# A change to a kernel

A Trainium2 kernel in raw Bass. Each change is traced through the code before it is run; then its result is given, and at the end why.

## The kernel

This version passes the check below. Parts that the changes do not touch are left out, as marked.

~~~python
import concourse.bass as bass
from concourse import mybir
from concourse.alu_op_type import AluOpType as ALU
from contextlib import ExitStack
FP32 = mybir.dt.float32
FP16 = mybir.dt.float16
I32 = mybir.dt.int32
I16 = mybir.dt.int16
ACT = mybir.ActivationFunctionType
AX = mybir.AxisListType
RMAX = bass.bass_isa.ReduceOp.max
RADD = bass.bass_isa.ReduceOp.add
P = 128
def build(nc, x, cond, wcond, W1, b1, W2, b2, out):
    B, C, T = x.shape
    S = wcond.shape[0]
    H = W1.shape[0]
    ROWS = B * C
    R = 512
    NB = ROWS // R
    RT = R // P
    KT = T // P
    HT = H // P
    WCH = 4
    HC = HT // WCH
    LOADS = 8
    HL = HT // LOADS
    THRESHOLD, QMAX, EPS = 0.05, 7.0, 1e-8
    TOP = float(2 ** 14)
    TINY = float(2.0 ** -100)
    TINY0 = float(2.0 ** -55)
    EXPONENT = 0x7F800000
    MAGIC = 1.5 * 2 ** 23
    HB = 4
    BB = R // C
    HALF = BB // 2
    MASKED = 2
    COUNTS1 = {0: (0,), 1: (1, 2), 2: (3,)}
    AHEAD, EARLY = 3, 6
    AFTER = {0: [(1, 3)], 1: [(1, 4)], 2: [(1, 5)], 3: [(1, 6), (1, 7)], **{j: [(1, j + 4)] for j in range(4, 12)}}
    for j, more in {8: (0,), 9: (1,), 10: (2, 3), 11: (4,), 12: (5, 6), 13: (7, 8), 14: (9, 10), 15: (11,)}.items():
        AFTER[j] = AFTER.get(j, []) + [(2, n) for n in more]
    TURNED = 12
    ORDER = [(1, j) for j in range(AHEAD)] + [piece for j in range(HT) for piece in AFTER[j]] \
        + [(2, j) for j in range(TURNED, HT)]
    STORES = [1] * 8 + [2] * 6 + [1] * 2
    DIRECT = 2
    x_v = x.rearrange("b c t -> (b c) t").rearrange("(n p) t -> p n t", p=P)
    x_cbt = x.rearrange("b c t -> c b t")
    out_v = out.rearrange("b c t -> (b c) t").rearrange("(n p) t -> p n t", p=P)
# ... lines 51 to 54 left out
    with ctx:
        def sb(name, shape, dt):
            return ctx.enter_context(nc.sbuf_tensor(name, shape, dt))
        def pb(name, shape, dt):
            return ctx.enter_context(nc.psum_tensor(name, shape, dt))
        def sem(name):
            return ctx.enter_context(nc.semaphore(name))
        NY = NB - 2
        y = sb("y", [P, NY, RT, T], FP32)
        yx = sb("yx", [P, RT, T], FP32)
# ... lines 65 to 84 left out
        b1t = sb("b1t", [P, HT], FP32)
        st = sb("st", [P, 128], FP32)
        ymax = sb("ymax", [P, NB * RT], FP32)
        ALL = slice(0, 2)
        CUT = {0: [(slice(m, m + 1), slice(n, n + 1)) for m in (0, 1) for n in (0, 1)],
# ... lines 90 to 92 left out
        PIECES = [(b, m, n) for b in range(NB) for m, n in CUT.get(b, [(ALL, ALL)])]
        LAST_OF = {b: i for i, (b, _, _) in enumerate(PIECES)}
        BY_VECTOR = (0, 1, 3)
        def y_of(b):
            return y[:, b, :, :] if b < NY else (yx[:, :, :], psEnd[1])[b - NY]
        def y_piece(b, m, n):
            return (y_of(b) if b < NY else psEnd[b - NY]).rearrange("p (m n) t -> p m n t", m=2)[:, m, n, :]
        def q_piece(b, m, n):
            return y_piece(b, m, n).bitcast(I16).rearrange("p m n (t w) -> p m n t w", w=2)[:, :, :, :, 0]
        def x_piece(b, m, n):
            return xhalf[b][m.start] if b in xhalf else xtail[b][:, m, n, :]
# ... lines 104 to 106 left out
        def f16(ap):
            return ap.bitcast(FP16).rearrange("p s r t -> p (s r t)")
        w1abs = y[:, 0:4, :, :].rearrange("p s r t -> p (s r) t")
        w1s = y[:, 4:8, :, :].rearrange("p s r t -> p (s r) t")
        w2s = y[:, 8:12, :, :].rearrange("p s r t -> p (s r t)").rearrange("p (n h) -> p n h", n=RT)
        pos1 = f16(y[:, 12:14, :, :]).rearrange("p (j t) -> p j t", j=HT)
        mask1 = hsp[:, 0, :, :]
# ... lines 114 to 118 left out
        wdirect = ws[:, :, :, :].rearrange("p a b d -> p (a b d)").bitcast(FP32)\
            .rearrange("p (b r d) -> p b r d", b=DIRECT, d=C)
        ones_f, ramp, idf, wide_x = (yx[:, r, 0:P] for r in range(RT))
        wide_w, wide1, turned32 = (yx[:, r, P:2 * P] for r in range(3))
        cf = g[:, :, :]
        def place(ap):
            return ap.rearrange("p (m n t) -> p m n t", m=2, n=2)
# ... lines 126 to 137 left out
        APART = (6, 8, 9, 10, 11)
        XS = len(xtail)
# ... lines 140 to 142 left out
        def stat(n=1):
            s = [next(slots) for _ in range(n)]
            return st[:, s[0]:s[0] + n]
        wm1, wm2 = stat(LOADS), stat(RT)
        base, pcol, upper, pc64 = stat(), stat(), stat(), stat()
        m1, m1r, mxw0, mxw0r, bxw0, pxw0 = stat(), stat(), stat(2), stat(2), stat(2), stat(2)
        mx1, mx1r = stat(2), stat(2)
        mx2, mx2r = stat(), stat()
        dl1, nd1, dl2, nd2 = stat(), stat(), stat(), stat()
        rs1, rs1s, rs1r = stat(WCH), stat(), stat()
        n1, n1c, sm1, alpha1, alpha1p = stat(), stat(), stat(), stat(), stat()
# ... lines 154 to 157 left out
        n2, n2c, alpha2 = stat(), stat(), stat()
        pm, ms, mr = stat(KT), stat(2), stat(2)
        bc, pc, rc, s_c = stat(), stat(), stat(), stat()
        bh, bh2, ph, rh, s_h = stat(), stat(), stat(), stat(), stat()
        ascale, yscale = stat(), stat()
        ym, ymr, qs, qi = stat(), stat(), stat(), stat()
        magp, zero, first_gelu = stat(), stat(), stat()
        ps = pb("ps", [P, HB + 4, T], FP32)
        psH = ps[:, 0:HB, :]
        psC = ps[:, HB:HB + 2, :].rearrange("p i (k r) -> p (i k) r", k=KT // 2)
        psY = ps[:, HB + 2:, :]
        psCd = ps[:, HB:HB + 2, :].rearrange("p s (k r) -> p s k r", k=KT)
        psCd0 = psH[:, 0:2, :].rearrange("p s (k r) -> p s k r", k=KT)
        psN = ps[:, HB, :]
        psM = psY[:, 1, :].rearrange("p (q m) -> p q m", m=P)
        def direct(b, s):
            return [(xdirect[b][s * C:(s + 1) * C, 2 * h:2 * h + 2, :], x_cbt[:, bass.ds(b * BB + 4 * h + 2 * s, 2), :])
                    for h in range(2)]
        def rows_of_side(ap, half, s):
            first_row = (half * HALF + 2 * s) * C
            return ap[:, :, first_row:first_row + 2 * C]
        psEnd = [ps[:, 0:HB, :], ps[:, HB:, :]]
        cond_loaded, b1_loaded, b2_loaded = sem("cond_loaded"), sem("b1_loaded"), sem("b2_loaded")
        w1_loaded = [sem(f"w1_loaded{c}") for c in range(LOADS)]
        w2_loaded = [sem(f"w2_loaded{c}") for c in range(RT)]
        w_gathered = [sem("w_gathered0"), sem("w_gathered1")]
        pool_waited = sem("pool_waited")
        consts_made, idx_made, ids_made = sem("consts_made"), sem("idx_made"), sem("ids_made")
        b1_turned, zero_made = sem("b1_turned"), sem("zero_made")
        b1_ready, b1max_part, b1max_all = sem("b1_ready"), sem("b1max_part"), sem("b1max_all")
        wide_made, wide_turned = sem("wide_made"), sem("wide_turned")
        wd_gathered = [sem(f"wd_gathered{b}") for b in range(DIRECT)]
        c0_hi_made, c0_split = sem("c0_hi_made"), sem("c0_split")
        w1abs_made = sem("w1abs_made")
        relu_summed = sem("relu_summed")
        max2_part, max2_all = sem("max2_part"), sem("max2_all")
        sum1_part, sum1_all = sem("sum1_part"), sem("sum1_all")
        sum2_part, sum2_all = sem("sum2_part"), sem("sum2_all")
        delta1_ready = sem("delta1_ready")
        t1_made, t2_made = sem("t1_made"), sem("t2_made")
        w_turned, w_stored = sem("w_turned"), sem("w_stored")
        n1_counted, n2_counted = sem("n1_counted"), sem("n2_counted")
        n_read, n2_read = sem("n_read"), sem("n2_read")
        xd_loaded, xdirect_loaded = sem("xd_loaded"), sem("xdirect_loaded")
        xw_part, xw_all, xscale_ready = sem("xw_part"), sem("xw_all"), sem("xscale_ready")
        xhi_made, x_split = sem("xhi_made"), sem("x_split")
# ... lines 204 to 217 left out
        o_stored = sem("o_stored")
        block = ctx.enter_context(nc.Block())
        @block.sync
        def _(sp):
            def load_direct(b, sides):
                for s in sides:
                    for to, rows in direct(b, s):
                        sp.dma_start(to, rows).then_inc(xdirect_loaded, 16)
            def load_half(n, first_batch):
                for a in range(2):
                    sp.dma_start(xd[a * C:(a + 1) * C, :, :], x_cbt[:, bass.ds(first_batch, HALF), :])\
                        .then_inc(xd_loaded, 16)
            load_direct(0, (0,))
            for c in range(LOADS):
                sp.dma_start(w1s[:, c * HL:(c + 1) * HL, :], W1_v[:, c * HL:(c + 1) * HL, :]).then_inc(w1_loaded[c], 16)
            for n in range(RT):
                sp.dma_start(w2s[:, n, :], W2_v[:, n, :]).then_inc(w2_loaded[n], 16)
            sp.wait_ge(delta1_ready, 1)
            load_half(0, DIRECT * BB)
            sp.wait_ge(t1_made, HT // MASKED)
            sp.wait_ge(w1abs_made, LOADS)
            load_direct(1, (0, 1))
            with sp.Fori(1, 2 * (NB - DIRECT)) as n:
                sp.wait_ge(x_split, n)
                load_half(n, n * HALF + DIRECT * BB)
            def transfers(b, m, n):
                cut = [slice(i, i + 1) for i in range(m.start, m.stop)] if b in APART else [m]
                return [(slice(b * RT + 2 * c.start + n.start, b * RT + 2 * (c.stop - 1) + n.stop), x_piece(b, c, n), n) for c in cut]
            def rows_of(view, rows, n):
                return view[:, rows, :].rearrange("p (m n) t -> p m n t", n=n.stop - n.start)
            def load_tail(b):
                for rows, to, n in transfers(b, ALL, ALL):
                    sp.dma_start(to, rows_of(x_v, rows, n)).then_inc(xt_loaded[b], 16)
            def load_half_tail(b, h):
                m = slice(h, h + 1)
                sp.dma_start(x_piece(b, m, ALL), rows_of(x_v, slice(b * RT + 2 * h, b * RT + 2 * h + 2), ALL))\
                    .then_inc(xt_half_loaded[b][h], 16)
            sp.wait_ge(c_made, 2 * NB)
            load_tail(0)
            sp.wait_ge(h_summed, NB * HT - HT // 2)
            load_tail(1)
            sp.wait_ge(h_summed, NB * HT)
            for b in range(2, 4):
                load_tail(b)
            sp.wait_ge(y_moved, 1)
            sp.wait_ge(y_maxed, (NB - 1) * RT)
            load_tail(4)
            sp.wait_ge(h_split, NB * HT)
            load_tail(5)
            sp.wait_ge(quarters_used, 1)
            load_tail(6)
            sp.wait_ge(quarters_used, 2)
            load_tail(7)
            load_tail(8)
            sp.wait_ge(quarters_used, 3)
            load_tail(9)
            load_half_tail(10, 0)
            sp.wait_ge(eighth_used, 1)
            load_half_tail(10, 1)
            sp.wait_ge(y_summed, NB * RT)
            load_half_tail(11, 0)
            load_half_tail(11, 1)
            stores = 0
            for i, (b, m, n) in enumerate(PIECES):
                sp.wait_ge(o_made, i + 1)
                for rows, source, cols in transfers(b, m, n):
                    sp.dma_start(rows_of(out_v, rows, cols), source).then_inc(o_stored, 16)
                    stores += 1
                if i == LAST_OF[b] and b < NB - XS:
                    load_tail(b + XS)
            sp.wait_ge(o_stored, 16 * stores)
        @block.gpsimd
        def _(pool):
            def gather(b, columns):
                nc.gpsimd.tensor_copy(ids[:, :], columns).then_inc(ids_made, 1)
                pool.wait_ge(ids_made, b - DIRECT + 1)
                pool.sem_inc(pool_waited, 1)
                for j in range(BB):
                    nc.gpsimd.indirect_dma_start(
                        out=wg[:, j, :], out_offset=None, in_=w_rows[:, :],
                        in_offset=bass.IndirectOffsetOnAxis(ap=ids[:, j:j + 1], axis=0)).then_inc(w_gathered[j // HALF], 16)
            def gather_direct(b):
                for r in range(RT):
                    nc.gpsimd.indirect_dma_start(
                        out=wdirect[:, b, r, :], out_offset=None, in_=w_rows[:, :],
                        in_offset=bass.IndirectOffsetOnAxis(ap=idsd[:, b, r:r + 1], axis=0)).then_inc(wd_gathered[b], 16)
            pool.wait_ge(idx_made, 1)
            gather_direct(0)
            def all_max(part, count, out_ap, in_ap, all_sem):
                pool.wait_ge(part, count)
                pool.sem_inc(pool_waited, 1)
                nc.gpsimd.partition_all_reduce(out_ap, in_ap, P, RMAX).then_inc(all_sem, 1)
            def all_max_c(b):
                all_max(cmax_part, b, mr, ms, cmax_all)
            all_max(b1max_part, 1, mx1r[:, 1:2], mx1[:, 1:2], b1max_all)
            gather_direct(1)
            pool.wait_ge(sum1_part, 1)
            nc.gpsimd.partition_all_reduce(rs1r, rs1s, P, RADD).then_inc(sum1_all, 1)
            all_max(max2_part, 1, mx2r, mx2, max2_all)
            pool.wait_ge(sum2_part, 1)
            nc.gpsimd.partition_all_reduce(sum2r, sum2, P, RADD).then_inc(sum2_all, 1)
            def block_step(i, columns):
                all_max_c(i + 1)
                gather(i + 2, columns)
                for h in range(2):
                    all_max(xw_part, 2 * i + 1 + h, xwr, xw, xw_all)
            block_step(0, idx[:, 2 * BB:3 * BB])
            with pool.Fori(1, NB - 2) as i:
                pool.wait_ge(x_split, 2 * i)
                block_step(i, idx[:, bass.ds((i + 2) * BB, BB)])
            all_max_c(NB - 1)
            pool.wait_ge(ymax_part, 1)
            nc.gpsimd.partition_all_reduce(ymr, ym, P, RMAX).then_inc(ymax_all, 1)
        @block.tensor
        def _(pe):
            def condition(b, half):
                pe.wait_ge(x_split, 2 * (b - DIRECT) + half + 1)
                pe.wait_ge(c_copied, 2 * (b - 1) + half)
                for k in range(KT):
                    tk = slice(k * P, (k + 1) * P)
                    for j in range(HALF):
                        n = half * HALF + j
                        for a in range(2):
                            last = nc.tensor.matmul(psC[:, k, j * C:(j + 1) * C], xs[:, n, tk], ws[:, a, n, :],
                                                    start=(a == 0), stop=(a == 1))
                last.then_inc(c_made, 1)
            def condition_direct(b, half, bank):
                for k in range(KT):
                    for j in range(2):
                        for s in range(2):
                            side = slice(s * C, (s + 1) * C)
                            last = nc.tensor.matmul(bank[:, s, k, j * C:(j + 1) * C],
                                                    xdirect[b][side, 2 * half + j, k * P:(k + 1) * P],
                                                    wdirect[side, b, 2 * half + j, :], start=True, stop=True)
                last.then_inc(c_made, 1)
            def all_partitions(q, wide):
                nc.tensor.transpose(psM[:, q, :], wide, idf).then_inc(wide_turned, 1)
            def first(b, j, wait_bank=True, wait_c=True):
                if wait_bank:
                    pe.wait_ge(g_made, HT * b + j - HB + 1)
                for k in range(KT):
                    if wait_c and j == 0 and k % (KT // 2) == 0:
                        pe.wait_ge(c_split, 2 * (b - 1) + k // (KT // 2) + 1)
                    for a in range(2):
                        last = nc.tensor.matmul(psH[:, j % HB, :], T1T[:, k, j * P:(j + 1) * P], csp[:, a, k, :],
                                                start=(k == 0 and a == 0), stop=(k == KT - 1 and a == 1))
                last.then_inc(h_summed, 1)
            def second(b, r, wait_bank=True):
                if wait_bank:
                    pe.wait_ge(y_stored, RT * b + r - 1)
                for j in range(HT):
                    if r == 0:
                        pe.wait_ge(h_split, HT * b + j + 1)
                    for a in range(2):
                        last = nc.tensor.matmul(psY[:, r % 2, :], hsp[:, a, j, r * P:(r + 1) * P], T2T[:, j, :],
                                                start=(j == 0 and a == 0), stop=(j == HT - 1 and a == 1))
                last.then_inc(y_summed, 1)
            def count1(c):
                pe.wait_ge(t1_made, (c + 1) * HC // MASKED)
                for j in range(c * HC, (c + 1) * HC):
                    last = nc.tensor.matmul(psN, ones[:, :], mask1[:, j, :], start=(j == 0), stop=(j == HT - 1))
                if c == WCH - 1:
                    last.then_inc(n1_counted, 1)
            def count2():
                pe.wait_ge(t2_made, WCH)
                for n in range(RT):
                    for c in range(WCH):
                        hc = slice(c * T, (c + 1) * T)
                        nc.tensor.matmul(psN, ones[:, :], tern2[:, n, hc], start=(n == 0 and c == 0), stop=False)
                        last = nc.tensor.matmul(psN, twos[:, :], neg2[:, n, hc], start=False,
                                                stop=(n == RT - 1 and c == WCH - 1))
                last.then_inc(n2_counted, 1)
            def turn(n, pieces):
                if n >= 2:
                    pe.wait_ge(w_stored, n - 1)
                for q, piece in enumerate(pieces):
                    for m, (part, factor) in enumerate(piece):
                        last = nc.tensor.matmul(psY[:, n % 2, q * P:(q + 1) * P], part, factor[:, :],
                                                start=(m == 0), stop=(m == len(piece) - 1))
                last.then_inc(w_turned, 1)
            def turn1(j):
                pe.wait_ge(t1_made, j // MASKED + 1)
                tk = [slice(k * P, (k + 1) * P) for k in range(KT)]
                turn(ORDER.index((1, j)), [((pos1[:, j, t], ident2), (mask1[:, j, t], nident)) for t in tk])
            def turn2(j):
                pe.wait_ge(t2_made, j // HC + 1)
                turn(ORDER.index((2, j)), [((tern2[:, n, j * P:(j + 1) * P], ident),) for n in range(RT)])
            pe.wait_ge(consts_made, 1)
            pe.wait_ge(b1_loaded, 16)
            nc.tensor.transpose(psY[:, 0, 0:HT], b1r[:, :], idf[0:HT, 0:HT]).then_inc(b1_turned, 1)
            pe.wait_ge(wide_made, 1)
            all_partitions(0, wide_x)
            pe.wait_ge(wide_made, 2)
            all_partitions(1, wide_w)
            pe.wait_ge(xdirect_loaded, 64)
            pe.wait_ge(wd_gathered[0], 16 * RT)
            condition_direct(0, 0, psCd)
            condition_direct(0, 1, psCd0)
            pe.wait_ge(wide_made, 3)
            all_partitions(2, wide1)
            pe.wait_ge(b1_ready, 1)
            for j in range(AHEAD):
                turn1(j)
            pe.wait_ge(c0_split, 4)
            for j in range(HT):
                pe.wait_ge(w_stored, ORDER.index((1, j)) + 1)
                first(0, j, wait_bank=j >= HB, wait_c=False)
                for c in COUNTS1.get(j, ()):
                    count1(c)
                for weight, n in AFTER[j]:
                    turn1(n) if weight == 1 else turn2(n)
            for j in range(TURNED, HT):
                turn2(j)
            pe.wait_ge(n_read, 1)
            count2()
            pe.wait_ge(w_stored, 2 * HT)
            def block_step(i, first_block):
                if not first_block:
                    condition(i + 1, 0)
                second(i, 0, wait_bank=not first_block)
                if first_block:
                    pe.wait_ge(xdirect_loaded, 128)
                    pe.wait_ge(wd_gathered[1], 16 * RT)
                    pe.wait_ge(n2_read, 1)
                    condition_direct(1, 0, psCd)
                else:
                    condition(i + 1, 1)
                second(i, 1, wait_bank=not first_block)
                if first_block:
                    pe.wait_ge(c_copied, 1)
                    condition_direct(1, 1, psCd)
                for r in range(2, RT):
                    second(i, r)
# ... lines 451 to 453 left out
            with pe.Fori(1, NB - 1) as i:
                block_step(i, False)
            def last_second(r, j, last):
                for a in range(2):
                    ins = nc.tensor.matmul(psEnd[1][:, r, :], hsp[:, a, j, r * P:(r + 1) * P], T2T[:, j, :],
                                           start=(j == 0 and a == 0), stop=(last and a == 1))
                return ins
# ... lines 461 to 468 left out
            LATE = HT - 2
            def finish(r, from_j):
                for j in range(from_j, HT):
                    if r == 0:
                        pe.wait_ge(h_split, HT * (NB - 1) + j + 1)
                    ins = last_second(r, j, j == HT - 1)
                ins.then_inc(y_summed, 1)
            finish(0, 3 * HT // 4)
            finish(1, 3 * HT // 4)
            for r in (2, 3):
                for j in range(3 * HT // 4, LATE):
                    ins = last_second(r, j, False)
            ins.then_inc(eighth_used, 1)
            finish(2, LATE)
            finish(3, LATE)
        @block.scalar
        def _(act):
            act.dma_start(condb[:, :], cond.rearrange("(a b) -> a b", a=1).to_broadcast([P, B])).then_inc(cond_loaded, 16)
            for to, rows in direct(0, 1):
                act.dma_start(to, rows).then_inc(xdirect_loaded, 16)
            act.dma_start(b1r[:, :], b1.rearrange("(j p) -> j p", p=P)).then_inc(b1_loaded, 16)
            def copy_c(b, half):
                act.wait_ge(c_made, 2 * b + half + 1)
                rows = slice(half * HALF * C, (half + 1) * HALF * C)
                nc.scalar.activation(cf[:, :, rows], psC[:, :, :], ACT.Copy, scale=cinv[:, half:half + 1]).then_inc(c_copied, 1)
            def copy_c_direct(b, half):
                act.wait_ge(c_made, 2 * b + half + 1)
                nc.scalar.activation(rows_of_side(cf, half, 0), psCd[:, 0, :, :], ACT.Copy)
                nc.scalar.activation(rows_of_side(cf, half, 1), psCd[:, 1, :, :], ACT.Copy).then_inc(c_copied, 1)
            def high_c0(half, bank):
                act.wait_ge(cscale_ready, 1)
                act.wait_ge(c_made, half + 1)
                for s in range(2):
                    nc.scalar.activation(rows_of_side(csp[:, 0, :, :], half, s), bank[:, s, :, :], ACT.Copy, scale=s_c)\
                        .then_inc(c0_hi_made, 1)
            def high_x(n, half):
                act.wait_ge(xscale_ready, n + 1)
                js = slice(half * HALF, (half + 1) * HALF)
                nc.scalar.activation(xs[:, js, :], xd, ACT.Copy, scale=sxw[:, 0:1])
                nc.scalar.activation(ws[:, 0, js, :], wg[:, js, :], ACT.Copy, scale=sxw[:, 1:2]).then_inc(xhi_made, 1)
            def high_c(b):
                act.wait_ge(cscale_ready, b + 1)
                act.wait_ge(c_copied, 2 * b)
                for k in (slice(0, KT // 2), slice(KT // 2, KT)):
                    nc.scalar.activation(csp[:, 0, k, :], cf[:, k, :], ACT.Copy, scale=s_c).then_inc(chi_made, 1)
            def gelu(b, j, wait_slot=True):
                act.wait_ge(h_summed, HT * b + j + 1)
                if wait_slot:
                    act.wait_ge(h_split, HT * b + j - HB + 1)
                nc.scalar.activation(g[:, j % HB, :], psH[:, j % HB, :], ACT.Gelu, bias=b1t[:, j:j + 1],
                                     scale=ascale).then_inc(g_made, 1)
            def high_h(b, j):
                act.wait_ge(g_made, HT * b + j + 1)
                nc.scalar.activation(hsp[:, 0, j, :], g[:, j % HB, :], ACT.Copy, scale=s_h).then_inc(hhi_made, 1)
            def hidden(b, beside, wait_c=True):
                act.wait_ge(hscale_ready, b + 1)
                if wait_c:
                    act.wait_ge(c_split, 2 * b)
                for j in range(HT):
                    gelu(b, j, wait_slot=j >= HB)
                    if j:
                        high_h(b, j - 1)
                    beside(j)
                high_h(b, HT - 1)
            def store(n):
                weight, j = ORDER[n]
                act.wait_ge(w_turned, n + 1)
                if weight == 1:
                    nc.scalar.activation(T1T[:, :, j * P:(j + 1) * P],
                                         psY[:, n % 2, :].rearrange("p (k h) -> p k h", k=KT), ACT.Copy).then_inc(w_stored, 1)
                else:
                    nc.scalar.activation(T2T[:, j, :], psY[:, n % 2, :], ACT.Copy).then_inc(w_stored, 1)
            act.wait_ge(zero_made, 1)
            nc.scalar.activation(first_gelu, zero, ACT.Gelu)
            def absolute(c):
                act.wait_ge(w1_loaded[c], 16)
                nc.scalar.activation(w1abs[:, c * HL:(c + 1) * HL, :], w1s[:, c * HL:(c + 1) * HL, :], ACT.Abs)\
                    .then_inc(w1abs_made, 1)
            for c in range(5):
                absolute(c)
            high_c0(0, psCd)
            absolute(5)
            absolute(6)
            high_c0(1, psCd0)
            absolute(7)
            act.dma_start(b2b[:, :], b2.rearrange("(a n) -> a n", a=1).to_broadcast([P, T])).then_inc(b2_loaded, 16)
            act.wait_ge(delta1_ready, 1)
            act.wait_ge(w1abs_made, LOADS)
            def relu1(c):
                dump = T2T[:, c * HC:(c + 1) * HC, :]
                nc.scalar.activation(dump, w1abs[:, c * HC:(c + 1) * HC, :], ACT.Relu, bias=nd1,
                                     accum_out=rs1[:, c:c + 1]).then_inc(relu_summed, 1)
            relu1(0)
            store(0)
            store(1)
            relu1(1)
            store(2)
            relu1(2)
            store(3)
            relu1(3)
            act.wait_ge(relu_summed, WCH)
            for n in range(4, EARLY):
                store(n)
            def stores(j):
                done = EARLY + sum(STORES[:j])
                for n in range(done, done + STORES[j]):
                    store(n)
            hidden(0, stores, wait_c=False)
            for n in range(EARLY + sum(STORES), 2 * HT):
                store(n)
            act.wait_ge(h_split, HT)
            copy_c_direct(1, 0)
            def block_step(i, first_block=False, last=False):
                if not first_block:
                    act.wait_ge(h_split, HT * i + HT)
                    copy_c(i + 1, 0)
                copy_c_direct(1, 1) if first_block else copy_c(i + 1, 1)
                high_c(i + 1)
                if not last:
                    high_x(2 * i, 0)
                hidden(i + 1, lambda j: high_x(2 * i + 1, 1) if j == 5 and not last else None)
            block_step(0, first_block=True)
            with act.Fori(1, NB - 2) as i:
                block_step(i)
            block_step(NB - 2, last=True)
            act.wait_ge(y_stored, RT * (NB - 1))
            nc.scalar.activation(psEnd[0], yx[:, :, :], ACT.Copy).then_inc(y_moved, 1)
            act.wait_ge(q_ready, 1)
            act.wait_ge(y_moved, 1)
            for i, piece in enumerate(PIECES):
                if i not in BY_VECTOR:
                    nc.scalar.activation(y_piece(*piece), y_piece(*piece), ACT.Identity, scale=qi, bias=magp).then_inc(q_rounded, 1)
        @block.vector
        def _(dve):
            steps = [0]
            def link(ins):
                steps[0] += 1
                ins.then_inc(dve_step, 1)
                dve.wait_ge(dve_step, steps[0])
            def bits(ap):
                return ap.bitcast(I32)
            def max_c(b, lk):
                dve.wait_ge(c_copied, 2 * b)
                lk(nc.vector.tensor_reduce(pm, cf, AX.X, ALU.max, apply_absolute_value=True))
                nc.vector.tensor_reduce(ms[:, 0:1], pm, AX.X, ALU.max)
                nc.vector.tensor_reduce(ms[:, 1:2], pm, AX.X, ALU.add).then_inc(cmax_part, 1)
            def scale_c(b, lk):
                dve.wait_ge(cmax_all, b)
                lk(nc.vector.tensor_scalar(bc, mr[:, 0:1], TINY, None, ALU.max))
                lk(nc.vector.tensor_scalar(bits(pc), bits(bc), EXPONENT, None, ALU.bitwise_and))
                lk(nc.vector.reciprocal(rc, pc))
                nc.vector.tensor_scalar(s_c, rc, TOP, None, ALU.mult).then_inc(cscale_ready, 1)
            def scale_h(b, lk):
                lk(nc.vector.tensor_scalar(bh, mr[:, 1:2], alpha1p, mx1r[:, 1:2], ALU.mult, ALU.add))
                lk(nc.vector.tensor_scalar(bh2, bh, TINY, None, ALU.max))
                lk(nc.vector.tensor_scalar(bits(ph), bits(bh2), EXPONENT, None, ALU.bitwise_and))
                lk(nc.vector.reciprocal(rh, ph))
                nc.vector.tensor_scalar(s_h, rh, TOP, None, ALU.mult)
                nc.vector.tensor_scalar(ascale, pc, 1.0 / TOP, alpha1, ALU.mult, ALU.mult).then_inc(hscale_ready, 1)
            def low_c(b):
                dve.wait_ge(cscale_ready, b + 1)
                for h in range(2):
                    dve.wait_ge(chi_made, 2 * (b - 1) + h + 1)
                    k = slice(h * KT // 2, (h + 1) * KT // 2)
                    nc.vector.scalar_tensor_tensor(out=csp[:, 1, k, :].rearrange("p k r -> p (k r)"),
                                                   in0=cf[:, k, :].rearrange("p k r -> p (k r)"), scalar=s_c,
                                                   in1=csp[:, 0, k, :].rearrange("p k r -> p (k r)"),
                                                   op0=ALU.mult, op1=ALU.subtract).then_inc(c_split, 1)
            def low_h(b, j):
                dve.wait_ge(hhi_made, HT * b + j + 1)
                nc.vector.scalar_tensor_tensor(out=hsp[:, 1, j, :], in0=g[:, j % HB, :], scalar=s_h,
                                               in1=hsp[:, 0, j, :], op0=ALU.mult, op1=ALU.subtract).then_inc(h_split, 1)
            def store_y(b, r, tile_y, bank=None):
                dve.wait_ge(y_summed, RT * b + r + 1)
                nc.vector.scalar_tensor_tensor(out=tile_y, in0=psY[:, r % 2, :] if bank is None else bank, scalar=yscale, in1=b2b[:, :],
                                               op0=ALU.mult, op1=ALU.add).then_inc(y_stored, 1)
            def max_y(b, r, tile_y, slot, wait_last=True):
                dve.wait_ge(y_stored, RT * b + r + 1)
                if wait_last:
                    dve.wait_ge(y_maxed, RT * b + r)
                nc.vector.tensor_reduce(slot, tile_y, AX.X, ALU.max, apply_absolute_value=True).then_inc(y_maxed, 1)
            def ternary2(c):
                hc = slice(c * HC * P, (c + 1) * HC * P)
                link(nc.vector.tensor_scalar(neg2[:, :, hc], w2s[:, :, hc], nd2, None, ALU.is_lt))
                nc.vector.scalar_tensor_tensor(out=tern2[:, :, hc], in0=w2s[:, :, hc], scalar=dl2, in1=neg2[:, :, hc],
                                               op0=ALU.is_gt, op1=ALU.subtract).then_inc(t2_made, 1)
            def low_c0(half, s, bank):
                dve.wait_ge(c0_hi_made, 2 * half + s + 1)
                nc.vector.scalar_tensor_tensor(out=rows_of_side(csp[:, 1, :, :], half, s), in0=bank[:, s, :, :], scalar=s_c,
                                               in1=rows_of_side(csp[:, 0, :, :], half, s),
                                               op0=ALU.mult, op1=ALU.subtract).then_inc(c0_split, 1)
            def max_xw(n, half, b):
                dve.wait_ge(xd_loaded, 32 * n + 32)
                dve.wait_ge(w_gathered[half], 16 * HALF * (b - DIRECT) + 16 * HALF)
                js = slice(half * HALF, (half + 1) * HALF)
                nc.vector.tensor_reduce(xw[:, 0:1], xd, AX.XY, ALU.max, apply_absolute_value=True)
                nc.vector.tensor_reduce(xw[:, 1:2], wg[:, js, :], AX.XY, ALU.max, apply_absolute_value=True)\
                    .then_inc(xw_part, 1)
            def scale_xw(n, half, lk):
                dve.wait_ge(xw_all, n + 1)
                lk(nc.vector.tensor_scalar(bxw, xwr, TINY, None, ALU.max))
                lk(nc.vector.tensor_scalar(bits(pxw), bits(bxw), EXPONENT, None, ALU.bitwise_and))
                lk(nc.vector.reciprocal(rxw, pxw))
                nc.vector.tensor_scalar(sxw, rxw, TOP, None, ALU.mult).then_inc(xscale_ready, 1)
                lk(nc.vector.tensor_scalar(cinv[:, half:half + 1], pxw[:, 0:1], 1.0 / TOP, None, ALU.mult))
                lk(nc.vector.tensor_scalar(cinv[:, half:half + 1], cinv[:, half:half + 1], 1.0 / TOP, pxw[:, 1:2],
                                           ALU.mult, ALU.mult))
            def low_x(n, half):
                dve.wait_ge(xhi_made, n + 1)
                dve.wait_ge(xscale_ready, n + 1)
                js = slice(half * HALF, (half + 1) * HALF)
                def flat(ap):
                    return ap.rearrange("p b t -> p (b t)")
                low = flat(xs[C:P, js, :])
                nc.vector.scalar_tensor_tensor(out=low, in0=flat(xd[C:P, :, :]), scalar=sxw[C:P, 0:1], in1=low,
                                               op0=ALU.mult, op1=ALU.subtract)
                nc.vector.scalar_tensor_tensor(out=flat(ws[:, 1, js, :]), in0=flat(wg[:, js, :]), scalar=sxw[:, 1:2],
                                               in1=flat(ws[:, 0, js, :]), op0=ALU.mult, op1=ALU.subtract)\
                    .then_inc(x_split, 1)
# ... lines 688 to 700 left out
            link(nc.vector.tensor_tensor(idt, idt, condb[:, :], ALU.add))
            link(nc.vector.tensor_scalar(idt, idt, 0.0, float(S - 1), ALU.max, ALU.min))
            link(nc.vector.tensor_scalar(idx[:, :], idt, float(C), pc64, ALU.mult, ALU.add))
            by_side = idx[:, 0:DIRECT * BB].rearrange("p (g s j) -> p s g j", s=2, j=2)
            for s in range(2):
                side = slice(s * C, (s + 1) * C)
                last = nc.vector.tensor_copy(idsd[side, :, :].rearrange("p b (h j) -> p (b h) j", j=2), by_side[side, s, :, :])
            last.then_inc(idx_made, 1)
            nc.vector.tensor_scalar(idf, ramp, pcol, None, ALU.is_equal)
            nc.vector.memset(ones[:, :], 1.0)
            nc.vector.memset(twos[:, :], 2.0)
            nc.vector.tensor_scalar(ident[:, :], ramp, pcol, None, ALU.is_equal)
            nc.vector.tensor_scalar(ident2[:, :], ramp, pcol, 2.0, ALU.is_equal, ALU.mult)
            nc.vector.tensor_scalar(nident[:, :], ramp, pcol, -1.0, ALU.is_equal, ALU.mult).then_inc(consts_made, 1)
            def wide(to, column):
                nc.vector.tensor_scalar(to, ones_f, column, None, ALU.mult).then_inc(wide_made, 1)
            def max_w1(c):
                dve.wait_ge(w1_loaded[c], 16)
                return nc.vector.tensor_reduce(wm1[:, c:c + 1], w1s[:, c * HL:(c + 1) * HL, :], AX.XY, ALU.max,
                                               apply_absolute_value=True)
            dve.wait_ge(xdirect_loaded, 64)
            link(nc.vector.tensor_reduce(mxw0[:, 0:1], xdirect[0], AX.XY, ALU.max, apply_absolute_value=True))
            wide(wide_x, mxw0[:, 0:1])
            max_w1(0)
            dve.wait_ge(b1_turned, 1)
            nc.vector.tensor_copy(b1t[:, :], psY[:, 0, 0:HT]).then_inc(b1_ready, 1)
            dve.wait_ge(b1_ready, 1)
            nc.vector.tensor_reduce(mx1[:, 1:2], b1t[:, :], AX.X, ALU.max, apply_absolute_value=True).then_inc(b1max_part, 1)
            max_w1(1)
            dve.wait_ge(wd_gathered[0], 16 * RT)
            link(nc.vector.tensor_reduce(mxw0[:, 1:2], wdirect[:, 0, :, :], AX.XY, ALU.max, apply_absolute_value=True))
            wide(wide_w, mxw0[:, 1:2])
            max_w1(2)
            dve.wait_ge(wide_turned, 2)
            link(nc.vector.tensor_reduce(mxw0r, psM[:, 0:2, :], AX.X, ALU.max))
            link(nc.vector.tensor_scalar(bxw0, mxw0r, TINY0, None, ALU.max))
            link(nc.vector.tensor_scalar(bits(pxw0), bits(bxw0), EXPONENT, None, ALU.bitwise_and))
            link(nc.vector.tensor_scalar(pc, pxw0[:, 0:1], float(2 * C), pxw0[:, 1:2], ALU.mult, ALU.mult))
            link(nc.vector.reciprocal(rc, pc))
            nc.vector.tensor_scalar(s_c, rc, TOP, None, ALU.mult).then_inc(cscale_ready, 1)
            nc.vector.tensor_scalar(mr[:, 1:2], pc, float(2 * KT), None, ALU.mult)
            for c in range(3, LOADS):
                last = max_w1(c)
            link(last)
            link(nc.vector.tensor_reduce(m1, wm1, AX.X, ALU.max))
            wide(wide1, m1)
            dve.wait_ge(cscale_ready, 1)
            low_c0(0, 0, psCd)
            dve.wait_ge(wide_turned, 3)
            link(nc.vector.tensor_reduce(m1r, psM[:, 2, :], AX.X, ALU.max))
            nc.vector.tensor_scalar(dl1, m1r, THRESHOLD, None, ALU.mult)
            link(nc.vector.tensor_scalar(nd1, m1r, -THRESHOLD, None, ALU.mult))
            dve.sem_inc(delta1_ready, 1)
            def flat1(w, c):
                return w[:, c * MASKED:(c + 1) * MASKED, :].rearrange("p j t -> p (j t)")
            def masks1(c):
                nc.vector.tensor_scalar(flat1(mask1, c), flat1(w1abs, c), dl1, None, ALU.is_gt)
                nc.vector.tensor_scalar(flat1(pos1, c), flat1(w1s, c), dl1, None, ALU.is_gt).then_inc(t1_made, 1)
            dve.wait_ge(w1abs_made, LOADS)
            masks1(0)
            low_c0(0, 1, psCd)
            low_c0(1, 0, psCd0)
            low_c0(1, 1, psCd0)
            for c in range(1, HT // MASKED):
                masks1(c)
            def max_w2(n):
                dve.wait_ge(w2_loaded[n], 16)
                return nc.vector.tensor_reduce(wm2[:, n:n + 1], w2s[:, n, :], AX.X, ALU.max,
                                               apply_absolute_value=True)
            dve.wait_ge(relu_summed, WCH)
            nc.vector.tensor_reduce(rs1s, rs1, AX.X, ALU.add).then_inc(sum1_part, 1)
            dve.wait_ge(n1_counted, 1)
            nc.vector.tensor_reduce(n1, psN, AX.X, ALU.add).then_inc(n_read, 1)
            dve.wait_ge(n_read, 1)
            link(nc.vector.tensor_scalar(n1c, n1, 1.0, None, ALU.max))
            link(nc.vector.reciprocal(n1c, n1c))
            dve.wait_ge(sum1_all, 1)
            link(nc.vector.scalar_tensor_tensor(out=sm1, in0=n1, scalar=dl1, in1=rs1r, op0=ALU.mult, op1=ALU.add))
            link(nc.vector.tensor_scalar(alpha1, sm1, n1c, None, ALU.mult))
            link(nc.vector.tensor_scalar(alpha1p, alpha1, float(P), None, ALU.mult))
# ... lines 781 to 783 left out
            for n in range(RT):
                last = max_w2(n)
                if n >= 2:
                    low_h(0, n - 2)
            link(last)
            nc.vector.tensor_reduce(mx2, wm2, AX.X, ALU.max).then_inc(max2_part, 1)
            low_h(0, 2)
            dve.wait_ge(max2_all, 1)
# ... lines 792 to 799 left out
            for n in range(RT):
                link(nc.vector.scalar_tensor_tensor(out=dump_v, in0=w2s[:, n, :], scalar=1.0, in1=tern2[:, n, :],
                                                    op0=ALU.mult, op1=ALU.mult, accum_out=aw2[:, n:n + 1]))
                if n == 0:
                    dve.wait_ge(n2_counted, 1)
                    nc.vector.tensor_reduce(n2, psN, AX.X, ALU.add).then_inc(n2_read, 1)
            nc.vector.tensor_reduce(sum2, aw2, AX.X, ALU.add).then_inc(sum2_part, 1)
            dve.wait_ge(n2_read, 1)
            link(nc.vector.tensor_scalar(n2c, n2, 1.0, None, ALU.max))
# ... lines 809 to 842 left out
            def tiles_of(b):
                return lambda r: y_of(b)[:, r, :], lambda r: ymax[:, RT * b + r:RT * b + r + 1]
            block_step(0, *tiles_of(0), link, True)
            STEPS = 19
# ... lines 847 to 849 left out
                def lk(ins):
                    done[0] += 1
                    ins.then_inc(dve_step, 1)
                    dve.wait_ge(dve_step, STEPS * i + (start + done[0]))
# ... lines 854 to 862 left out
            dve.wait_ge(y_maxed, RT * NB)
            nc.vector.tensor_reduce(ym, ymax[:, :], AX.X, ALU.max).then_inc(ymax_part, 1)
            dve.wait_ge(ymax_all, 1)
            link(nc.vector.tensor_scalar(qs, ymr, 1.0 / QMAX, EPS, ALU.mult, ALU.add))
            nc.vector.reciprocal(qi, qs).then_inc(q_ready, 1)
            def rounded(i):
                nc.vector.tensor_scalar(y_piece(*PIECES[i]), y_piece(*PIECES[i]), qi, MAGIC, ALU.mult, ALU.add)\
                    .then_inc(q_rounded_vector, 1)
            def added(i):
                b = PIECES[i][0]
                if i in BY_VECTOR:
                    dve.wait_ge(q_rounded_vector, BY_VECTOR.index(i) + 1)
                else:
                    dve.wait_ge(q_rounded, i + 1 - sum(v < i for v in BY_VECTOR))
                if b in xhalf:
                    dve.wait_ge(xt_half_loaded[b][PIECES[i][1].start], 16)
                else:
                    dve.wait_ge(xt_loaded[b], 32 if b in APART else 16)
                nc.vector.scalar_tensor_tensor(out=x_piece(*PIECES[i]), in0=q_piece(*PIECES[i]), scalar=qs, in1=x_piece(*PIECES[i]),
                                               op0=ALU.mult, op1=ALU.add).then_inc(o_made, 1)
# ... lines 883 to 889 left out
_INS = ['x', 'itok_B_1_198', 'L0_cond_weights', 'L0_ffn_W1', 'L0_ffn_b1', 'L0_ffn_W2', 'L0_ffn_b2']
def kernel(**inputs):
# ... lines 892 to 898 left out
    for name in _INS:
        a = _np.ascontiguousarray(inputs[name])
        arrays[f"in_{name}"] = a
        args.append(nc.dram_tensor(f"in_{name}", a.shape, _mybir.dt.from_np(a.dtype), kind="ExternalInput").ap())
    out = nc.dram_tensor("out_0", arrays["in_x"].shape, FP32, kind="ExternalOutput").ap()
# ... lines 904 to 907 left out
~~~

## The check

Each version is built for the chip and then run in the instruction-level simulator with its race detector on. The run must end, and the outputs must be finite and agree with the reference within bounds. A version can fail by a data race, a semaphore race, a deadlock, NaN or inf, wrong values, a read of memory that it has not written, or a refusal by the build. The simulator fills memory that was never written with NaN and refuses most reads of bytes that still belong to an earlier tile.

## Change 1, to the kernel above

~~~diff
--- before.py
+++ after.py
@@ -35,7 +35,6 @@
     BB = R // C
     HALF = BB // 2
     MASKED = 2
-    COUNTS1 = {0: (0,), 1: (1, 2), 2: (3,)}
     AHEAD, EARLY = 3, 6
     AFTER = {0: [(1, 3)], 1: [(1, 4)], 2: [(1, 5)], 3: [(1, 6), (1, 7)], **{j: [(1, j + 4)] for j in range(4, 12)}}
     for j, more in {8: (0,), 9: (1,), 10: (2, 3), 11: (4,), 12: (5, 6), 13: (7, 8), 14: (9, 10), 15: (11,)}.items():
@@ -168,6 +167,7 @@
         psY = ps[:, HB + 2:, :]
         psCd = ps[:, HB:HB + 2, :].rearrange("p s (k r) -> p s k r", k=KT)
         psCd0 = psH[:, 0:2, :].rearrange("p s (k r) -> p s k r", k=KT)
+        psCd1 = psH[:, 2:4, :].rearrange("p s (k r) -> p s k r", k=KT)
         psN = ps[:, HB, :]
         psM = psY[:, 1, :].rearrange("p (q m) -> p q m", m=P)
         def direct(b, s):
@@ -185,7 +185,8 @@
         consts_made, idx_made, ids_made = sem("consts_made"), sem("idx_made"), sem("ids_made")
         b1_turned, zero_made = sem("b1_turned"), sem("zero_made")
         b1_ready, b1max_part, b1max_all = sem("b1_ready"), sem("b1max_part"), sem("b1max_all")
-        wide_made, wide_turned = sem("wide_made"), sem("wide_turned")
+        wide_made, wide_turned, wide_used = sem("wide_made"), sem("wide_turned"), sem("wide_used")
+        mask1_made = sem("mask1_made")
         wd_gathered = [sem(f"wd_gathered{b}") for b in range(DIRECT)]
         c0_hi_made, c0_split = sem("c0_hi_made"), sem("c0_split")
         w1abs_made = sem("w1abs_made")
@@ -227,9 +228,9 @@
                 for a in range(2):
                     sp.dma_start(xd[a * C:(a + 1) * C, :, :], x_cbt[:, bass.ds(first_batch, HALF), :])\
                         .then_inc(xd_loaded, 16)
-            load_direct(0, (0,))
             for c in range(LOADS):
                 sp.dma_start(w1s[:, c * HL:(c + 1) * HL, :], W1_v[:, c * HL:(c + 1) * HL, :]).then_inc(w1_loaded[c], 16)
+            load_direct(0, (0, 1))
             for n in range(RT):
                 sp.dma_start(w2s[:, n, :], W2_v[:, n, :]).then_inc(w2_loaded[n], 16)
             sp.wait_ge(delta1_ready, 1)
@@ -373,7 +374,7 @@
                                                 start=(j == 0 and a == 0), stop=(j == HT - 1 and a == 1))
                 last.then_inc(y_summed, 1)
             def count1(c):
-                pe.wait_ge(t1_made, (c + 1) * HC // MASKED)
+                pe.wait_ge(mask1_made, c + 1)
                 for j in range(c * HC, (c + 1) * HC):
                     last = nc.tensor.matmul(psN, ones[:, :], mask1[:, j, :], start=(j == 0), stop=(j == HT - 1))
                 if c == WCH - 1:
@@ -406,24 +407,27 @@
             pe.wait_ge(b1_loaded, 16)
             nc.tensor.transpose(psY[:, 0, 0:HT], b1r[:, :], idf[0:HT, 0:HT]).then_inc(b1_turned, 1)
             pe.wait_ge(wide_made, 1)
-            all_partitions(0, wide_x)
+            all_partitions(2, wide1)
+            pe.wait_ge(b1_ready, 1)
+            count1(0)
+            count1(1)
             pe.wait_ge(wide_made, 2)
             all_partitions(1, wide_w)
+            pe.wait_ge(wide_made, 3)
+            all_partitions(0, wide_x)
             pe.wait_ge(xdirect_loaded, 64)
             pe.wait_ge(wd_gathered[0], 16 * RT)
-            condition_direct(0, 0, psCd)
-            condition_direct(0, 1, psCd0)
-            pe.wait_ge(wide_made, 3)
-            all_partitions(2, wide1)
-            pe.wait_ge(b1_ready, 1)
+            condition_direct(0, 0, psCd0)
+            condition_direct(0, 1, psCd1)
+            count1(2)
+            count1(3)
+            pe.wait_ge(wide_used, 1)
             for j in range(AHEAD):
                 turn1(j)
             pe.wait_ge(c0_split, 4)
             for j in range(HT):
                 pe.wait_ge(w_stored, ORDER.index((1, j)) + 1)
                 first(0, j, wait_bank=j >= HB, wait_c=False)
-                for c in COUNTS1.get(j, ()):
-                    count1(c)
                 for weight, n in AFTER[j]:
                     turn1(n) if weight == 1 else turn2(n)
             for j in range(TURNED, HT):
@@ -484,8 +488,6 @@
         @block.scalar
         def _(act):
             act.dma_start(condb[:, :], cond.rearrange("(a b) -> a b", a=1).to_broadcast([P, B])).then_inc(cond_loaded, 16)
-            for to, rows in direct(0, 1):
-                act.dma_start(to, rows).then_inc(xdirect_loaded, 16)
             act.dma_start(b1r[:, :], b1.rearrange("(j p) -> j p", p=P)).then_inc(b1_loaded, 16)
             def copy_c(b, half):
                 act.wait_ge(c_made, 2 * b + half + 1)
@@ -544,13 +546,8 @@
                 act.wait_ge(w1_loaded[c], 16)
                 nc.scalar.activation(w1abs[:, c * HL:(c + 1) * HL, :], w1s[:, c * HL:(c + 1) * HL, :], ACT.Abs)\
                     .then_inc(w1abs_made, 1)
-            for c in range(5):
+            for c in range(LOADS):
                 absolute(c)
-            high_c0(0, psCd)
-            absolute(5)
-            absolute(6)
-            high_c0(1, psCd0)
-            absolute(7)
             act.dma_start(b2b[:, :], b2.rearrange("(a n) -> a n", a=1).to_broadcast([P, T])).then_inc(b2_loaded, 16)
             act.wait_ge(delta1_ready, 1)
             act.wait_ge(w1abs_made, LOADS)
@@ -559,13 +556,13 @@
                 nc.scalar.activation(dump, w1abs[:, c * HC:(c + 1) * HC, :], ACT.Relu, bias=nd1,
                                      accum_out=rs1[:, c:c + 1]).then_inc(relu_summed, 1)
             relu1(0)
-            store(0)
-            store(1)
             relu1(1)
-            store(2)
             relu1(2)
-            store(3)
+            high_c0(0, psCd0)
             relu1(3)
+            high_c0(1, psCd1)
+            for n in range(4):
+                store(n)
             act.wait_ge(relu_summed, WCH)
             for n in range(4, EARLY):
                 store(n)
@@ -718,51 +715,58 @@
                 dve.wait_ge(w1_loaded[c], 16)
                 return nc.vector.tensor_reduce(wm1[:, c:c + 1], w1s[:, c * HL:(c + 1) * HL, :], AX.XY, ALU.max,
                                                apply_absolute_value=True)
+            for c in range(LOADS):
+                last = max_w1(c)
+                if c == 0:
+                    dve.wait_ge(b1_turned, 1)
+                    nc.vector.tensor_copy(b1t[:, :], psY[:, 0, 0:HT]).then_inc(b1_ready, 1)
+                    dve.wait_ge(b1_ready, 1)
+                    nc.vector.tensor_reduce(mx1[:, 1:2], b1t[:, :], AX.X, ALU.max, apply_absolute_value=True)\
+                        .then_inc(b1max_part, 1)
+            link(last)
+            link(nc.vector.tensor_reduce(m1, wm1, AX.X, ALU.max))
+            wide(wide1, m1)
+            dve.wait_ge(wd_gathered[0], 16 * RT)
+            link(nc.vector.tensor_reduce(mxw0[:, 1:2], wdirect[:, 0, :, :], AX.XY, ALU.max, apply_absolute_value=True))
+            wide(wide_w, mxw0[:, 1:2])
+            dve.wait_ge(wide_turned, 1)
+            link(nc.vector.tensor_reduce(m1r, psM[:, 2, :], AX.X, ALU.max))
+            nc.vector.tensor_scalar(dl1, m1r, THRESHOLD, None, ALU.mult)
+            link(nc.vector.tensor_scalar(nd1, m1r, -THRESHOLD, None, ALU.mult))
+            dve.sem_inc(delta1_ready, 1)
+            def flat1(w, c, size):
+                return w[:, c * size:(c + 1) * size, :].rearrange("p j t -> p (j t)")
+            def mask_w1(c):
+                nc.vector.tensor_scalar(flat1(mask1, c, HC), flat1(w1abs, c, HC), dl1, None, ALU.is_gt).then_inc(mask1_made, 1)
+            def positive_w1(c):
+                nc.vector.tensor_scalar(flat1(pos1, c, MASKED), flat1(w1s, c, MASKED), dl1, None, ALU.is_gt).then_inc(t1_made, 1)
+            dve.wait_ge(w1abs_made, LOADS)
+            mask_w1(0)
+            mask_w1(1)
             dve.wait_ge(xdirect_loaded, 64)
             link(nc.vector.tensor_reduce(mxw0[:, 0:1], xdirect[0], AX.XY, ALU.max, apply_absolute_value=True))
             wide(wide_x, mxw0[:, 0:1])
-            max_w1(0)
-            dve.wait_ge(b1_turned, 1)
-            nc.vector.tensor_copy(b1t[:, :], psY[:, 0, 0:HT]).then_inc(b1_ready, 1)
-            dve.wait_ge(b1_ready, 1)
-            nc.vector.tensor_reduce(mx1[:, 1:2], b1t[:, :], AX.X, ALU.max, apply_absolute_value=True).then_inc(b1max_part, 1)
-            max_w1(1)
-            dve.wait_ge(wd_gathered[0], 16 * RT)
-            link(nc.vector.tensor_reduce(mxw0[:, 1:2], wdirect[:, 0, :, :], AX.XY, ALU.max, apply_absolute_value=True))
-            wide(wide_w, mxw0[:, 1:2])
-            max_w1(2)
-            dve.wait_ge(wide_turned, 2)
+            mask_w1(2)
+            dve.wait_ge(wide_turned, 3)
             link(nc.vector.tensor_reduce(mxw0r, psM[:, 0:2, :], AX.X, ALU.max))
+            dve.sem_inc(wide_used, 1)
             link(nc.vector.tensor_scalar(bxw0, mxw0r, TINY0, None, ALU.max))
             link(nc.vector.tensor_scalar(bits(pxw0), bits(bxw0), EXPONENT, None, ALU.bitwise_and))
             link(nc.vector.tensor_scalar(pc, pxw0[:, 0:1], float(2 * C), pxw0[:, 1:2], ALU.mult, ALU.mult))
             link(nc.vector.reciprocal(rc, pc))
             nc.vector.tensor_scalar(s_c, rc, TOP, None, ALU.mult).then_inc(cscale_ready, 1)
             nc.vector.tensor_scalar(mr[:, 1:2], pc, float(2 * KT), None, ALU.mult)
-            for c in range(3, LOADS):
-                last = max_w1(c)
-            link(last)
-            link(nc.vector.tensor_reduce(m1, wm1, AX.X, ALU.max))
-            wide(wide1, m1)
+            mask_w1(3)
+            for c in range(4):
+                positive_w1(c)
             dve.wait_ge(cscale_ready, 1)
-            low_c0(0, 0, psCd)
-            dve.wait_ge(wide_turned, 3)
-            link(nc.vector.tensor_reduce(m1r, psM[:, 2, :], AX.X, ALU.max))
-            nc.vector.tensor_scalar(dl1, m1r, THRESHOLD, None, ALU.mult)
-            link(nc.vector.tensor_scalar(nd1, m1r, -THRESHOLD, None, ALU.mult))
-            dve.sem_inc(delta1_ready, 1)
-            def flat1(w, c):
-                return w[:, c * MASKED:(c + 1) * MASKED, :].rearrange("p j t -> p (j t)")
-            def masks1(c):
-                nc.vector.tensor_scalar(flat1(mask1, c), flat1(w1abs, c), dl1, None, ALU.is_gt)
-                nc.vector.tensor_scalar(flat1(pos1, c), flat1(w1s, c), dl1, None, ALU.is_gt).then_inc(t1_made, 1)
-            dve.wait_ge(w1abs_made, LOADS)
-            masks1(0)
-            low_c0(0, 1, psCd)
-            low_c0(1, 0, psCd0)
-            low_c0(1, 1, psCd0)
-            for c in range(1, HT // MASKED):
-                masks1(c)
+            low_c0(0, 0, psCd0)
+            low_c0(0, 1, psCd0)
+            positive_w1(4)
+            low_c0(1, 0, psCd1)
+            low_c0(1, 1, psCd1)
+            for c in range(5, HT // MASKED):
+                positive_w1(c)
             def max_w2(n):
                 dve.wait_ge(w2_loaded[n], 16)
                 return nc.vector.tensor_reduce(wm2[:, n:n + 1], w2s[:, n, :], AX.X, ALU.max,
~~~

### Trace

1. The hunks, in order.
 - `COUNTS1` is removed, and `count1` leaves the `first` loop.
 - `psCd1` is added over PSUM banks 2 and 3.
 - Semaphores `wide_used` and `mask1_made` are added.
 - Sync queue: both sides of `load_direct(0, ...)` now come after the W1 loads. The scalar queue loses its two loads of side 1.
 - `count1` waits on `mask1_made`.
 - Tensor prologue: the transposes run as wide1, wide_w, wide_x. `count1(0..3)` goes among them, `condition_direct(0, ...)` uses `psCd0` and `psCd1`, and there is a wait on `wide_used` before `turn1`.
 - Scalar: all `absolute` calls come first, `high_c0` moves behind the relus, and `store(0..3)` move behind those.
 - Vector: the W1 maximum and `delta1_ready` come first, masks and positives are split, and the x scale comes later.

2. Sizes. `rearrange("p (n h) -> p n h")`, `psM` with `RT` = 4 quarters of a bank and `w1abs` over 4 slots fit T = 512, KT = 4, HT = 16, HC = 4, HL = 2, and C = 64, BB = 8, HALF = 4. A PSUM row `ps[:, i, :]` is 2048 bytes, one bank. psH is banks 0-3, psN is bank 4, psY is banks 6-7, and psM is bank 7.

3. Do the counts of `xdirect_loaded` still hold? Two sides of two DMAs give 4 * 16 = 64 for block 0, and `load_direct(1, (0, 1))` brings 128. The waits ask for 64 and 128. The second group is issued after `t1_made` reaches 8, which follows the vector wait for 64, so the groups cannot mix.

4. Do the counts of `wide_made` match? Vector makes wide1, wide_w, wide_x in that order; tensor waits 1, 2, 3 before `all_partitions(2, wide1)`, `(1, wide_w)` and `(0, wide_x)`. Vector reads `psM[:, 2, :]` after `wide_turned` 1. Could the wide_w transpose write bank 7 during that read? It stands behind `count1(1)`, which waits for `mask1_made` 2, and those masks follow the linked read. Closed. The wide_x transpose follows, and the read of `psM[:, 0:2, :]` waits for 3. `turn1` for n = 1 writes bank 7 only after `wide_used`, incremented after that linked read. Bank 6 is covered by `b1_ready`.

5. Does the count group survive? The matmuls j = 0..15 go to bank 4 with start only at j = 0. The conditions between them now write banks 0-3, so no start there clears bank 4; the Trainium skill (PSUM page) limits that clearing to the bank written. `count1(c)` waits for c + 1 masks of HC rows, and `mask_w1(0..3)` supply four. `n1_counted` comes once.

6. Do queues cycle? Scalar's eight `absolute` calls need only W1 loads. Vector needs `w1abs_made` 8, then x; tensor's `count1(0)` and `count1(1)` need masks 0 and 1, made before x. `mask_w1(2)` precedes the wait for `wide_turned` 3. Tensor's condition needs x and the gather only. `high_c0` needs `cscale_ready` and `c_made`; `low_c0` needs `c0_hi_made`. No cycle shows.

7. Are banks 0-3 free for the conditions and then for `first`? Nothing printed writes them earlier, and `pe.wait_ge(c0_split, 4)` precedes `first(0, 0)`. With `high_c0` on s = 1 while `low_c0` reads s = 0, the banks differ. Between halves they differ too.

8. What did `delta1_ready` promise, and to whom? The sync queue runs `sp.wait_ge(delta1_ready, 1)` and then `load_half(0, DIRECT * BB)`, which writes all of `xd`, [128, 4, 512] fp32. Before the change, the increment followed `wide_turned` 3, and tensor issued that third transpose after both other transposes and after `condition_direct(0, 0)` and `(0, 1)`. So the wait meant that every use of `idf`, `wide_x`, `wide_w`, `wide1` and of `xdirect[0]` by tensor was over.

9. After the change the increment follows only `wide_turned` 1. Still ahead at that moment are:
 - `wide(wide_x, mxw0[:, 0:1])`, which reads `ones_f` and writes `wide_x`;
 - the transposes of `wide_w` and `wide_x`, which read `idf`;
 - the tensor and vector reads of `xdirect[0]`.
 The sync queue can then issue `load_half(0)` while the masks run.

10. Does `xd` share bytes with these? The line that defines `xd` is left out. What is printed: `xd` is passed bare, as in `nc.scalar.activation(xs[:, js, :], xd, ...)`, while the visible raw buffers are sliced, so it looks like a view. Its shape is exactly that of `yx`, [P, RT, T]. `yx` is named for both y and x. It holds y only for block NB - 2, whose `store_y` comes in step NB - 2. The last x loads serve block NB - 1 and are split in step NB - 3, so the lifetimes fit.

11. Is there room for a separate `xd`? Per partition: y 14 * 8 KiB = 112, yx 8, T1T 16, T2T 16, csp 8, hsp 32, g 8, xs 8, taking the split buffers as 2 bytes per element. That is already about 208 KiB, which the Trainium skill (SBUF page) gives as roughly the usable amount. Another 8 KiB is unlikely, so `xd` almost certainly lies over something used only in the prologue. `yx` is the fitting one; `xdirect[0]` would be hit as well.

12. With `xd` over `yx`, `load_half(0)` writes `yx[:, 3, 0:128]` (wide_x), `yx[:, 2, 0:128]` (idf) and `yx[:, 0, 0:128]` (ones_f). The only wait before it is `delta1_ready`, since the DMA issues for W2 are not completions of compute. `wide_used` and `wide_turned` are not waited on by the sync queue. Nothing orders the DMA with the vector write of `wide_x` or with the tensor reads of `idf`.

13. The other places. `load_direct(1, ...)` still waits for `t1_made` 8 and `w1abs_made` 8, and all positives are behind all masks on vector. `mask1` is overwritten by `high_h(0, j)` only after `first(0, j)`, behind all four counts. These hold.

14. Weighing. The printed semaphores, banks and queue order hold up. The weakened meaning of `delta1_ready` leaves the first x load unordered with constants and transposes, on every schedule if `xd` overlies `yx`. A race would be reported before corrupted scales reach the output. The forecast is a data race, with the unseen definition of `xd` as the doubt.

Verdict before the run: it fails with a data race (chance of passing: 17 in 100).

### Result

The version failed with a data race.

~~~text
RaceCondition: Single-core race (core 0)
READ(yx) without proper synchronization with prior op WRITE(yx) that updates xd_loaded to 16, but this READ only waited on xd_loaded >= 0. The prior op is SDMA packets on HWDGE queue of SP (qSPDynamicHW) engines 0,1,2,3,4,5,6,7,8,9,10,11,12,13,14,15 (#16 on engine 0).
Prior Instruction I-69 :  SP DMACopy wait:S[delta1_ready]>=1 out=[dt.float32@yx_set:[[2048, 64], [512, 4], [1, 512]]] in=[dt.float32@in_x_set+524288:[[512, 64], [32768, 4], [1, 512]]] queue=qSPDynamicHW mode=Copy oob_is_err=True cce_op=AluOpType.bypass single_packet=False ant_dge_precooked=False  update:S[xd_loaded]+=16
Current Instruction I-332 :  PE Matmult wait:S[wide_made]>=2 out=[dt.float32@ps_set+3712:[[4096, 128], [1, 128]]] in=[dt.float32@yx_set+1024:[[2048, 128], [1, 128]], dt.float32@yx_set+128:[[2048, 128], [1, 128]]] start_tensor_calc=True stop_tensor_calc=True is_transpose=True tile_size=(128, 128) tile_position=(0, 0)  update:S[wide_turned]++1
~~~

## Trying a fix

Step 12 found it. I-69 is the first `load_half(0)` DMA, released by `delta1_ready` 1; I-332 is the `wide_w` transpose, reading `idf` at yx+1024 and `wide_w` at yx+128. The sync queue must instead wait for `wide_used`, which follows `wide_turned` 3.

~~~diff
--- before.py
+++ after.py
@@ -234,5 +234,5 @@
             for n in range(RT):
                 sp.dma_start(w2s[:, n, :], W2_v[:, n, :]).then_inc(w2_loaded[n], 16)
-            sp.wait_ge(delta1_ready, 1)
+            sp.wait_ge(wide_used, 1)
             load_half(0, DIRECT * BB)
             sp.wait_ge(t1_made, HT // MASKED)
~~~

`wide_used` rises after all three transposes, hence after the last write through `wide` and the last read of `idf` and `ones_f`. It needs no x load beyond block 0, which is issued earlier, so no cycle arises. The remaining risk is left-out buffer definitions: `relu1` still starts on the early `delta1_ready` and dumps into `T2T`, and the `b2b` load moved ahead of `high_c0`. Either could hide a second race, but a pass is likelier. Chance of passing: 78 in 100.

The patched version passed the check.

The run confirms that `wide_used` orders the first x load behind the constants and transposes; the patched version was not run on a chip. The patch cures the fault, with slightly more order than needed: `sp.wait_ge(wide_turned, 3)` in the same place would leave out only `mask_w1(2)` and the linked reduction, which reads PSUM; no run tried it. The load can no longer start beside `mask_w1(0)` to `mask_w1(2)`, nor beside the `wide_w` and `wide_x` transposes, which it raced. The forecast's worries over `T2T` and `b2b` were guesses at left-out buffers, and no fault showed there.

## Why change 1 failed

The deciding rule, that a read must be ordered against a DMA write of the same bytes, is the message's. The Trainium skill's architecture page likewise says that the engines synchronize only through semaphores.

In the passing kernel the increment of `delta1_ready` came behind all three transposes, and that protected the constants in `yx`.

A chip would be exposed too: x data can replace `idf` or the wide columns and spoil the scales, and `wide(wide_x, ...)` can overwrite loaded x (not run).

The trace in hindsight. Steps 8, 9 and 12 decided it, and they hold. Step 12's list of overwritten bytes omits `wide_w`, which the reported read uses.

Step 11 is false in "`xdirect[0]` would be hit as well". That tile is four rows of 512 floats, as large as `yx`, and is live beside `idf` and `wide_w`, so it cannot lie in `yx`, where the message puts the load.

Steps 10 and 11 inferred the home of `xd` from shape, lifetime and a space sum with guessed NB and element sizes, since its definition is left out. The message settles that doubt. The counts of steps 3 to 7 and 13 agree with the code, and the patched version passed with them untouched. Step 1 is imprecise in two places, neither of which bears on the result: `high_c0(0, psCd0)` stands before `relu1(3)`, and `count1(2)` and `count1(3)` stand behind all three transposes and both conditions.

To carry over. When a semaphore's increment is moved earlier, list every wait on it and recheck what each waiter relied on, including a DMA that reuses bytes of constants which other engines still read.
